# A change to a kernel

A Trainium2 kernel in raw Bass. Each change is traced through the code before it is run; then its result is given, and at the end why.

## The inputs

From the reference program:

~~~python
kernel_name = 'mk_macaron_d1_jaxref_r8_e16eb8'
_drawn_inputs = setup_inputs
def setup_inputs(seed: int=0):
    np.random.seed(seed)
    _w = jnp.asarray
    def _L0_attn_setup():
        import jax, jax.numpy as jnp
        import numpy as np
        B, S, E, H, G = (2, 256, 256, 16, 4)
        D = E // H
        key = jax.random.key(seed)
        ks = jax.random.split(key, 7)
        scale = 1.0 / np.sqrt(E)
        x = jax.random.normal(ks[0], (B, S, E), dtype=jnp.float32)
        Wq = jax.random.normal(ks[1], (H, E, D), dtype=jnp.float32) * scale
        bq = jax.random.normal(ks[2], (H, D), dtype=jnp.float32) * 0.02
        Wk = jax.random.normal(ks[3], (G, E, D), dtype=jnp.float32) * scale
        bk = jax.random.normal(ks[4], (G, D), dtype=jnp.float32) * 0.02
        Wv = jax.random.normal(ks[5], (G, E, D), dtype=jnp.float32) * scale
        bv = jax.random.normal(ks[6], (G, D), dtype=jnp.float32) * 0.02
        return {'x': x, 'Wq': Wq, 'bq': bq, 'Wk': Wk, 'bk': bk, 'Wv': Wv, 'bv': bv}
    _L0_attn_in = _L0_attn_setup()
    def _L0_ffn_setup():
        import jax, jax.numpy as jnp
        import numpy as np
        D_MODEL = 256
        D_EXPERT = 1024
        EPS = 1e-08
        def ternary_quant(w):
            scale = jnp.mean(jnp.abs(w)) + EPS
            q = jnp.clip(jnp.round(w / scale), -1.0, 1.0) * scale
            return w + jax.lax.stop_gradient(q - w)
        key = jax.random.key(seed)
        k_x, k_up, k_gate, k_down = jax.random.split(key, 4)
        std_in = 1.0 / np.sqrt(D_MODEL)
        std_exp = 1.0 / np.sqrt(D_EXPERT)
        return {'x': jax.random.normal(k_x, (4, 256, D_MODEL), dtype=jnp.float32), 'W_up': jax.random.normal(k_up, (D_EXPERT, D_MODEL), dtype=jnp.float32) * std_in, 'W_gate': jax.random.normal(k_gate, (D_EXPERT, D_MODEL), dtype=jnp.float32) * std_in, 'W_down': jax.random.normal(k_down, (D_MODEL, D_EXPERT), dtype=jnp.float32) * std_exp}
    _L0_ffn_in = _L0_ffn_setup()
    _d = {'L0_attn_x': _L0_attn_in['x'], 'L0_attn_Wq': _L0_attn_in['Wq'], 'L0_attn_bq': _L0_attn_in['bq'], 'L0_attn_Wk': _L0_attn_in['Wk'], 'L0_attn_bk': _L0_attn_in['bk'], 'L0_attn_Wv': _L0_attn_in['Wv'], 'L0_attn_bv': _L0_attn_in['bv'], 'L0_ffn_W_up': _L0_ffn_in['W_up'], 'L0_ffn_W_gate': _L0_ffn_in['W_gate'], 'L0_ffn_W_down': _L0_ffn_in['W_down']}
    _x0 = _d['L0_attn_x']
    _d['L0_attn_x'] = jax.random.normal(jax.random.fold_in(jax.random.key(seed), 1), (16, 256, 256), dtype=_x0.dtype)
    del _x0
    return _d
def setup_inputs(seed=0):
    import zlib
    import numpy as np
    out = dict(_drawn_inputs(seed))
    spreads = {}
    factors = {'L0_attn_bq': 8.0, 'L0_attn_bk': 8.0}
    for name, (base, spread) in spreads.items():
        noise = np.random.default_rng([zlib.crc32(name.encode()), seed]).standard_normal(out[name].shape)
        drawn = base * np.exp(spread * noise) if base else spread * noise
        out[name] = jnp.asarray(drawn.astype(out[name].dtype))
    for name, factor in factors.items():
        out[name] = (out[name] * factor).astype(out[name].dtype)
    return out
~~~

## The kernel

This version passes the check below. Parts that the changes do not touch are left out, as marked.

~~~python
from contextlib import ExitStack
import concourse.bass as bass
from concourse import mybir
P = 128
ALU = mybir.AluOpType
ACT = mybir.ActivationFunctionType
AXX = mybir.AxisListType.X
F32 = mybir.dt.float32
F16 = mybir.dt.float16
U32 = mybir.dt.uint32
I32 = mybir.dt.int32
RMAX = bass.bass_isa.ReduceOp.max
# ... lines 13 to 16 left out
MAX_UNIT = 4096.0
EXPONENT_BITS = 0x7F800000
RSQRT_GUESS = 0x5F3759DF
RSTD_STEPS = 12
def macaron_block(nc, x_in, Wq, bq, Wk, bk, Wv, bv, W_up, W_gate, W_down, out):
    NB, S, D = x_in.shape
    H, _, DH = Wq.shape
    G = Wk.shape[0]
    HPG = H // G
# ... lines 26 to 28 left out
    TC = 512
    TT = TC // P
    NC = NB * S // TC
    BC = TC // S
    QT = S // P
    NT = NC * TT
    HH = H // 2
    VW = 32
# ... lines 37 to 41 left out
    with ExitStack() as ctx:
        def sb(name, shape, dt=F32):
            return ctx.enter_context(nc.sbuf_tensor(name, shape, dt))
        def sem(name):
            return ctx.enter_context(nc.semaphore(name))
# ... lines 47 to 65 left out
        bq_col = sb("bq_col", [P, 2])
# ... lines 67 to 73 left out
        mv = sb("mv", [P, TT, 2])
        var = sb("var", [P, TT])
        rstd = sb("rstd", [P, TT])
        newton = sb("newton", [P, 2, TT])
        xn = sb("xn", [P, TT, D])
# ... lines 79 to 87 left out
        q_hi = sb("q_hi", [P, 2, TC], F16)
        q_lo = sb("q_lo", [P, 2, TC], F16)
# ... lines 90 to 92 left out
        q_st = sb("q_st", [P, 2, H, TC], F16)
        k_st = sb("k_st", [P, 2, G, TC], F16)
        k_mx = sb("k_mx", [P, 2, G, TC], F16)
        val = sb("val", [P, 2, TT, G, VW])
        rowmax = sb("rowmax", [P, 2, QT, H])
        sm_out = sb("sm_out", [P, 2, P + S], F16)
        mx_hi = sb("mx_hi", [HH, 2, S], F16)
        mx_32 = sb("mx_32", [HH, 2, S])
        mx_lo = sb("mx_lo", [HH, 2, S], F16)
        o_rec = sb("o_rec", [P, 2, H])
        o_norm = sb("o_norm", [P, 2, D])
        bank = [ctx.enter_context(nc.psum_tensor(f"bank{i}", [P, 512], F32)) for i in range(8)]
# ... lines 105 to 110 stand in the diff
        const_ready = sem("const_ready")
        pool_self = sem("pool_self")
        abs_ready = sem("abs_ready")
        wsum_ready = sem("wsum_ready")
        dve_self = sem("dve_self")
        tern_ready = sem("tern_ready")
        wtr_ready = sem("wtr_ready")
        wT_ready = sem("wT_ready")
        most_ready = sem("most_ready")
        bound_ready = sem("bound_ready")
# ... lines 121 to 126 stand in the diff
        silu_ready, hid_ready = sem("silu_ready"), sem("hid_ready")
        hh_ready, hl_ready = sem("hh_ready"), sem("hl_ready")
        acc_ready, res_done = sem("acc_ready"), sem("res_done")
        xT_ready = sem("xT_ready")
        qkv_ready = sem("qkv_ready")
        qkv_hi, qkv_lo = sem("qkv_hi"), sem("qkv_lo")
        vT_ready, vtr_ready, val_ready = sem("vT_ready"), sem("vtr_ready"), sem("val_ready")
        scr_written = sem("scr_written")
        st_loaded = [sem(f"st_loaded{n}") for n in range(2)]
        sm_ready, sm_done = sem("sm_ready"), sem("sm_done")
        mxT_ready, mx_ready, mxlo_ready = sem("mxT_ready"), sem("mx_ready"), sem("mxlo_ready")
        mx_loaded = [sem(f"mx_loaded{n}") for n in range(2)]
        st_ready, exp_done, prob_ready = sem("st_ready"), sem("exp_done"), sem("prob_ready")
        pv_ready, oT_ready = sem("pv_ready"), sem("oT_ready")
        otr_ready, rec_ready, onorm_ready = sem("otr_ready"), sem("rec_ready"), sem("onorm_ready")
        xadd_done = sem("xadd_done")
        out_done = sem("out_done")
        dve_passed, pe_passed, pool_passed = sem("dve_passed"), sem("pe_passed"), sem("pool_passed")
        N_SCR, N_ST = 4, 12
# ... lines 146 to 148 left out
        def _(sp):
# ... lines 150 to 171 left out
            def write_scratch(c, par):
                sp.wait_ge(qkv_lo, 3 * c + 3)
                for part, k_part, q_part in ((0, k_hi, q_hi), (1, k_lo, q_lo)):
                    sp.dma_start(k_scr[par, part].rearrange("g d t -> (g d) t"),
                                 k_part[G * DH:P, :]).then_inc(scr_written, 16)
                    sp.dma_start(q_scr[par, part].rearrange("(m h) d t -> (h d) m t", m=2),
                                 q_part[:, :, :]).then_inc(scr_written, 16)
            def read_scratch(c, par):
                sp.wait_ge(scr_written, 16 * N_SCR * (c + 1))
                for n, (q_part, k_part) in enumerate(((0, 0), (1, 0), (0, 1), (1, 1))):
                    rows = slice(n * DH, (n + 1) * DH)
                    for dst, scr, part in ((k_mx, k_scr, k_part), (k_st, k_scr, k_part), (q_st, q_scr, q_part)):
                        sp.dma_start(dst[rows, par, :, :],
                                     scr[par, part].rearrange("h d t -> d h t")).then_inc(st_loaded[par], 16)
            def load_max(b, k, half):
                par, seq = k // 2 % 2, k % 2
                sp.wait_ge(mxlo_ready, 2 * b + half + 1)
                heads, cols = slice(half * HH, (half + 1) * HH), slice(seq * S, (seq + 1) * S)
                sp.dma_start(q_st[64:65, par, heads, cols], mx_hi[:, half, :]).then_inc(mx_loaded[half], 16)
                sp.dma_start(q_st[65:66, par, heads, cols], mx_lo[:, half, :]).then_inc(mx_loaded[half], 16)
            def attention_pair(pair, last):
                c0 = 2 * pair
                for k in range(4):
# ... lines 195 to 205 stand in the diff
            write_scratch(0, 0)
            read_scratch(0, 0)
            write_scratch(1, 1)
            read_scratch(1, 1)
            load_max(0, 0, 0)
            load_max(0, 0, 1)
            with sp.Fori(0, NC // 2 - 1) as i:
                attention_pair(i, False)
            attention_pair(NC // 2 - 1, True)
            for c in range(NC):
                sp.wait_ge(res_done, 2 + NT + TT * (c + 1))
                sp.dma_start(out_dram[:, TT * c:TT * (c + 1), :],
                             x[:, TT * c:TT * (c + 1), :]).then_inc(out_done, 16)
            sp.wait_ge(out_done, 16 * NC)
        @block.gpsimd
        def _(pool):
            steps = [0]
            def step(ins):
                steps[0] += 1
                ins.then_inc(pool_self, 1)
# ... lines 226 to 243 left out
            pool.memset(o_norm[:, :, :], 0.0).then_inc(xadd_done, 2)
            pool.wait_ge(xadd_done, 2)
            pool.wait_ge(most_ready, 1)
            pool.partition_all_reduce(qk_bound[:, :], qk_most[:, :], P, RMAX).then_inc(bound_ready, 1)
            def causal(n, par):
                pool.wait_ge(exp_done, 3 * n + 3)
                pool.sem_inc(pool_passed)
                early = prob[:, par, 0:2, :].rearrange("p i (h q) -> p (i h) q", q=S)[:, :, 0:P]
                late = prob[:, par, 2, :].rearrange("p (h q) -> p h q", q=P)
                pool.affine_select(out=early, in_=early, compare_op=ALU.is_ge, fill=0.0, base=0,
                                   pattern=[[0, HPG], [1, P]], channel_multiplier=-1)
                pool.affine_select(out=late, in_=late, compare_op=ALU.is_ge, fill=0.0, base=0,
                                   pattern=[[0, HPG], [1, P]], channel_multiplier=-1).then_inc(prob_ready, 1)
            def max_rest(b, half):
                pool.wait_ge(mx_ready, 2 * b + half + 1)
                if not isinstance(b, int) or b > 0:
                    pool.wait_ge(mx_loaded[half], 32 * b)
                pool.tensor_tensor(mx_lo[:, half, :], mx_32[:, half, :], mx_hi[:, half, :],
                                   ALU.subtract).then_inc(mxlo_ready, 1)
# ... lines 263 to 282 stand in the diff
        @block.scalar
        def _(act):
            def abs_sum(m):
                act.wait_ge(ld_w[m], 16)
                if m:
                    act.wait_ge(abs_ready, m)
                act.activation(w_abs, w_raw[:, m, :], ACT.Abs, accum_out=w_sum[:, m:m + 1]).then_inc(abs_ready, 1)
            def copy_weights(m):
                dst = (wT_up[:, :, :], wT_gate[:, :, :],
                       wT_down[:, :, :].rearrange("p (a n) d -> p a (n d)", a=2))[m]
                for t in range(2):
                    act.wait_ge(wtr_ready, 2 * m + t + 1)
                    act.activation(dst[:, t, :], bank16[2 * m + t], ACT.Copy).then_inc(wT_ready, 1)
            def x_high(n, q, par):
                for d in range(ND):
                    act.wait_ge(tr_ready, 2 * q + d + 1)
                    act.activation(xh[:, par, d, :], TR[d][:, :], ACT.Copy).then_inc(xh_ready, 1)
            def feed_forward(ph):
                def chunk(c, par, nxt):
                    for e in range(NE):
# ... lines 303 to 306 left out
                        act.activation(silu[:, e % 2, :], U[e % 2][:, :], ACT.Silu,
                                       scale=w_scale[:, 0:1]).then_inc(silu_ready, 1)
# ... lines 309 to 319 left out
                with act.Fori(0, NC // 2 - 1) as i:
                    chunk(2 * i + 1, 1, True)
                    chunk(2 * i + 2, 0, True)
                chunk(NC - 1, 1, False)
            def xT_copy(c):
                for d in range(ND):
                    act.wait_ge(tr_ready, 2 * (NC + c) + d + 1)
                    act.activation(xT[:, d, :], MI[d][:, :], ACT.Copy).then_inc(xT_ready, 1)
            def project_high(c):
                act.wait_ge(qkv_ready, 3 * c + 1)
                act.activation(vT[:, :], MI[0][0:G * DH, :], ACT.Identity, bias=bkv_col[0:G * DH, :]).then_inc(vT_ready, 1)
                if not (isinstance(c, int) and c == 0):
# ... lines 332 to 341 stand in the diff
                               MI[1][:, 0:TT * G * DH].rearrange("p (t g d) -> p t g d", t=TT, g=G),
                               ACT.Copy).then_inc(val_ready, 1)
            def max_copy(b, half):
# ... lines 345 to 352 stand in the diff
                    act.wait_ge(st_ready, 3 * n + i + 1)
                    act.activation(prob[:, par, i, :], ST[i][:, :], ACT.Exp,
                                   scale=qk_scale[:, 4:5]).then_inc(exp_done, 1)
            def attention_pair(pair, last):
                c0 = 2 * pair
                for k in range(4):
                    b, odd = 2 * c0 + k, k % 2
                    c, par = c0 + k // 2, k // 2
                    for g in range(G):
# ... lines 362 to 390 stand in the diff
            abs_sum(0)
            abs_sum(1)
            copy_weights(0)
            feed_forward(0)
            attention()
            feed_forward(1)
        @block.vector
        def _(dve):
            steps = [0]
            def step(ins):
                steps[0] += 1
                ins.then_inc(dve_self, 1)
                dve.wait_ge(dve_self, steps[0])
            def scale_of(m):
# ... lines 405 to 407 left out
                dve.tensor_scalar(w_thr[:, m, 0:1], w_scale[:, m:m + 1], 0.5, None, ALU.mult)
                step(dve.tensor_scalar(w_thr[:, m, 1:2], w_scale[:, m:m + 1], -0.5, None, ALU.mult))
            def ternary(m):
                if m:
                    dve.wait_ge(wtr_ready, 2 * m)
                step(dve.tensor_scalar(w_neg, w_raw[:, m, :], w_thr[:, m, 1:2], None, ALU.is_lt))
                dve.scalar_tensor_tensor(out=w_tern[:, :], in0=w_raw[:, m, :], scalar=w_thr[:, m, 0:1],
                                         in1=w_neg, op0=ALU.is_gt, op1=ALU.subtract).then_inc(tern_ready, 1)
            def ln_1(q, t0):
                for t in range(TT):
                    ins = dve.bn_stats(stats[:, t, :], x[:, t0 + t, :])
# ... lines 419 to 424 stand in the diff
                ins.then_inc(ln_mv, 1)
            def ln_3(q):
                dve.wait_ge(ln_mv, q + 1)
                dve.tensor_scalar(var[:, :], mv[:, :, 1], LN_EPS, None, ALU.add).then_inc(ln_rstd, 1)
                dve.wait_ge(ln_rstd, RSTD_STEPS * q + 1)
                dve.tensor_scalar(rstd[:, :].bitcast(U32), var[:, :].bitcast(U32), 1, None,
                                  ALU.logical_shift_right).then_inc(ln_rstd, 1)
                dve.wait_ge(ln_rstd, RSTD_STEPS * q + 2)
                dve.tensor_scalar(rstd[:, :].bitcast(I32), rstd[:, :].bitcast(I32), -1.0, float(RSQRT_GUESS),
                                  ALU.mult, ALU.add).then_inc(ln_rstd, 1)
                for n in range(3):
                    dve.wait_ge(ln_rstd, RSTD_STEPS * q + 3 + 3 * n)
                    dve.tensor_tensor(newton[:, 0, :], var[:, :], rstd[:, :], ALU.mult).then_inc(ln_rstd, 1)
                    dve.wait_ge(ln_rstd, RSTD_STEPS * q + 4 + 3 * n)
                    dve.scalar_tensor_tensor(out=newton[:, 1, :], in0=newton[:, 0, :], scalar=-0.5, in1=rstd[:, :],
                                             op0=ALU.mult, op1=ALU.mult).then_inc(ln_rstd, 1)
                    dve.wait_ge(ln_rstd, RSTD_STEPS * q + 5 + 3 * n)
                    dve.scalar_tensor_tensor(out=rstd[:, :], in0=newton[:, 1, :], scalar=1.5, in1=rstd[:, :],
                                             op0=ALU.add, op1=ALU.mult).then_inc(ln_rstd, 1)
            def ln_4(q, t0):
                dve.wait_ge(ln_rstd, RSTD_STEPS * (q + 1))
                if not (isinstance(q, int) and q == 0):
                    dve.wait_ge(tr_ready, 2 * q)
                for t in range(TT):
                    ins = dve.tensor_scalar(xn[:, t, :], x[:, t0 + t, :], mv[:, t, 0:1], rstd[:, t:t + 1],
                                            ALU.subtract, ALU.mult)
                ins.then_inc(xn_ready, 1)
# ... lines 452 to 515 left out
            def scale_projections():
                dve.wait_ge(ld_attn, 16 * 10)
                step(dve.memset(qk_ends[:, :, :], 0.0))
                for n, op in enumerate((ALU.max, ALU.min)):
# ... lines 520 to 522 left out
                    ins = dve.tensor_copy(qk_ends[G * DH:P, n, 3:4], bkv_col[G * DH:P, :])
                step(ins)
                dve.scalar_tensor_tensor(out=qk_most[:, :], in0=qk_ends[:, 1, :], scalar=-1.0, in1=qk_ends[:, 0, :],
                                         op0=ALU.mult, op1=ALU.max).then_inc(most_ready, 1)
# ... lines 527 to 533 left out
                step(dve.tensor_scalar(qk_scale[:, 2:4], qk_scale[:, 2:4], QK_BOUND, None, ALU.mult))
                step(dve.tensor_tensor(qk_scale[:, 5:6], qk_scale[:, 2:3], qk_scale[:, 3:4], ALU.mult))
                step(dve.reciprocal(qk_scale[:, 6:7], qk_scale[:, 5:6]))
                dve.tensor_scalar(qk_scale[:, 4:5], qk_scale[:, 6:7], float(DH) ** -0.5, None,
                                  ALU.mult).then_inc(attn_w_ready, 1)
                all_q = wq[:, :, :].rearrange("p t n -> p (t n)")
                dve.tensor_scalar(all_q, all_q, qk_scale[:, 2:3], None, ALU.mult)
                dve.tensor_scalar(wkv[:, :, G * DH:P], wkv[:, :, G * DH:P], qk_scale[:, 3:4], None,
                                  ALU.mult).then_inc(attn_w_ready, 1)
# ... lines 543 to 558 stand in the diff
                    dve.tensor_tensor_reduce(sm_out[:, j % 2, 0:P], SM[j % 2][:, 0:P], mask[:, P:S], 1.0, MASKED,
# ... lines 560 to 573 stand in the diff
                    b, odd = 2 * c0 + k, k % 2
# ... lines 575 to 595 stand in the diff
                    dve.wait_ge(res_done, 2 + TT * (c + 1))
                    ln_1(q, TT * c)
# ... lines 598 to 609 stand in the diff
                    attention_pair(i, False)
                attention_pair(NC // 2 - 1, True)
            scale_of(0)
            step(dve.reciprocal(h_unit[:, 1:2], w_scale[:, 0:1]))
            step(dve.tensor_scalar(h_unit[:, 0:1], h_unit[:, 1:2], 0.5, None, ALU.mult))
            ternary(0)
            dve.memset(newton[:, :, :], 0.0).then_inc(res_done, 2)
# ... lines 617 to 621 left out
        def _(pe):
# ... lines 623 to 627 left out
            def weight_transposes(m):
                pe.wait_ge(tern_ready, m + 1)
                for t in range(2):
                    for j in range(8):
                        n, d = (j, t) if m < 2 else (4 * t + j // 2, j % 2)
                        at = n * D + d * P if m < 2 else d * F + n * P
                        ins = pe.transpose(bank16[2 * m + t][:, j * P:(j + 1) * P], w_tern[:, at:at + P], ident16[:, :])
                    ins.then_inc(wtr_ready, 1)
            def x_transposes(q, ready):
                pe.wait_ge(xn_ready, q + 1)
                for d in range(ND):
                    for ready_sem, count in ready[d]:
                        pe.wait_ge(ready_sem, count)
                    for t in range(TT):
                        ins = pe.transpose(TR[d][:, t * P:(t + 1) * P], xn[:, t, d * P:(d + 1) * P], ident32[:, :])
                    ins.then_inc(tr_ready, 1)
            def feed_forward(ph):
                def up_gate(s, e, par):
                    for w, banks, done in ((wT_up, U, u_ready), (wT_gate, GT, g_ready)):
                        if not (isinstance(s, int) and s < 2):
                            pe.wait_ge(silu_ready if w is wT_up else hid_ready, s - 1)
                        for d in range(ND):
                            for part in (xh, xl):
                                ins = pe.matmul(banks[e % 2][:, :], w[:, d, e * P:(e + 1) * P], part[:, par, d, :],
                                                start=(d == 0 and part is xh), stop=(d == ND - 1 and part is xl))
                        ins.then_inc(done, 1)
                def down_half(c, par, t, half):
# ... lines 655 to 657 left out
                    for e in range(half * 4, half * 4 + 4):
                        for part in (hh, hl):
                            ins = pe.matmul(ACC[t % 2][:, 0:D], part[:, par, e, t * P:(t + 1) * P], wT_down[:, e, :],
# ... lines 661 to 689 left out
                with pe.Fori(0, NC // 2 - 1) as i:
                    chunk(2 * i + 1, 1, True, True)
                    chunk(2 * i + 2, 0, True, True)
                chunk(NC - 1, 1, True, False)
                pe.wait_ge(hl_ready, 64 * (ph + 1))
                for t in range(TT):
                    down_half(NC - 1, 1, t, 0)
                    down_half(NC - 1, 1, t, 1)
            def project(c, m):
                w = wkv[:, :, :] if m == 0 else wq[:, :, (m - 1) * P:m * P]
# ... lines 700 to 722 stand in the diff
                    for qt in range(QT):
                        at = seq * S
                        ins = pe.matmul(SM[j % 2][:, qt * P:qt * P + (qt + 1) * P],
                                        q_st[:, par, h, at + qt * P:at + (qt + 1) * P],
                                        k_mx[:, par, g, at:at + (qt + 1) * P], start=True, stop=True)
# ... lines 728 to 735 stand in the diff
                par, seq = k // 2 % 2, k % 2
                if g % 2 == 0:
                    pe.wait_ge(mx_loaded[g // 2], 32 * (b + 1))
                at, heads = seq * S, slice(HPG * g, HPG * (g + 1))
                for i in range(3):
                    if not (isinstance(n, int) and n == 0):
                        pe.wait_ge(exp_done, 3 * n + i - 2)
                    if i < 2:
                        keys, queries = at, q_st[:, par, HPG * g + 2 * i:HPG * g + 2 * i + 2, at:at + S]
                    else:
                        keys, queries = at + P, q_st[:, par, heads, at + P:at + S]
                    pe.matmul(ST[i][:, :], k_st[:, par, g, keys:keys + P], queries,
                              start=True, stop=True).then_inc(st_ready, 1)
            def outputs(n, k, g):
                par, seq = k // 2 % 2, k % 2
                pe.wait_ge(prob_ready, n + 1)
                if not (isinstance(n, int) and n == 0):
                    pe.wait_ge(oT_ready, n)
                for j in range(HPG):
                    rows = slice(VW * j, VW * (j + 1))
                    pe.matmul(PV[rows, 0:S], val[:, par, QT * seq, g, :],
                              prob[:, g % 2, j // 2, (j % 2) * S:(j % 2 + 1) * S], start=True, stop=False,
                              tile_position=(0, VW * j))
                for j in range(HPG):
                    rows = slice(VW * j, VW * (j + 1))
                    ins = pe.matmul(PV[rows, P:S], val[:, par, QT * seq + 1, g, :],
                                    prob[:, g % 2, 2, j * P:(j + 1) * P], start=False, stop=True,
                                    tile_position=(0, VW * j))
                ins.then_inc(pv_ready, 1)
            def output_transposes(b, k, prev):
                pe.wait_ge(oT_ready, G * (b + 1))
                for qt in range(QT):
                    pe.wait_ge(*prev[qt])
                    for g in range(G):
                        ins = pe.transpose(MI[qt][:, g * P:(g + 1) * P], oT[:, k % 2, g, qt * P:(qt + 1) * P], ident32[:, :])
                    ins.then_inc(otr_ready, 1)
            def attention_pair(pair, last):
                c0 = 2 * pair
# ... lines 774 to 833 stand in the diff
            pe.wait_ge(const_ready, 1)
            weight_sum(0)
            weight_sum(1)
            weight_transposes(0)
            feed_forward(0)
            attention()
            feed_forward(1)
# ... lines 841 to 859 left out
~~~

## The check

Each version is built for the chip and then run in the instruction-level simulator with its race detector on. The run must end, and the outputs must be finite and agree with the reference within bounds. A version can fail by a data race, a semaphore race, a deadlock, NaN or inf, wrong values, a read of memory that it has not written, or a refusal by the build. The simulator fills memory that was never written with NaN and refuses most reads of bytes that still belong to an earlier tile. The race detector takes semaphore waits and drains, with what follows from them, as order. Queue order serves between TensorE's matmuls and transposes, except in the row-tile case below; on another engine it does not order a compute instruction's write after an earlier compute instruction's read, whatever the distance. It also counts as data races, when nothing orders them, two engines on one PSUM bank and 32-partition quadrant, reads included; two matmuls from different row tiles of one tiling mode into one bank and quadrant; and two Pool instructions in which different Q7 cores both read or both write the same 16 partitions, the cores being counted from each operand's start partition. A wait on an engine's compute instruction covers its earlier compute instructions. Most reads of SBUF or PSUM bytes last written under another tensor's name are refused, padding included.

## Change 1, to the kernel above

~~~diff
--- before.py
+++ after.py
@@ -105,6 +105,7 @@
         bank16 = [b[:, :].bitcast(F16) for b in bank]
         U, GT, ACC, TR = bank[0:2], bank[2:4], bank[4:6], bank[6:8]
         SM, ST, PV, MI = bank[0:2], bank[2:5], bank[5], bank[6:8]
+        MT = PV[:, S:2 * S]
         ld_w = [sem(f"ld_w{m}") for m in range(3)]
         ld_x0, ld_x1, ld_xr = sem("ld_x0"), sem("ld_x1"), sem("ld_xr")
         ld_attn = sem("ld_attn")
@@ -121,6 +122,7 @@
         attn_w_ready = sem("attn_w_ready")
         ln_stats, ln_mv, ln_rstd = sem("ln_stats"), sem("ln_mv"), sem("ln_rstd")
         xn_ready = sem("xn_ready")
+        xn_centred = sem("xn_centred")
         tr_ready = sem("tr_ready")
         xh_ready, xl_ready = sem("xh_ready"), sem("xl_ready")
         u_ready, g_ready = sem("u_ready"), sem("g_ready")
@@ -195,11 +197,11 @@
                     b, odd = 2 * c0 + k, k % 2
                     c, par = c0 + k // 2, k // 2
                     for g in range(G):
-                        if g in (1, 3) and not (last and k == 3):
+                        if g in (0, 2) and not (last and k == 3):
                             load_max(b + 1, k + 1, g // 2)
+                        if odd and g == 1 and not last:
+                            write_scratch(c + 2, par)
                         if odd and g == 2 and not last:
-                            write_scratch(c + 2, par)
-                        if odd and g == 3 and not last:
                             sp.wait_ge(st_ready, 3 * G * (b + 1))
                             read_scratch(c + 2, par)
             sp.wait_ge(const_ready, 3)
@@ -263,20 +265,40 @@
             def attention_pair(pair, last):
                 c0 = 2 * pair
                 for k in range(4):
-                    b = 2 * c0 + k
+                    b, odd = 2 * c0 + k, k % 2
                     for g in range(G):
                         end = last and k == 3
-                        if not (end and g == 3):
-                            causal(4 * b + g + 1, (g + 1) % 2)
-                        if g in (1, 3) and not end:
+                        if g in (0, 2) and not end:
                             max_rest(b + 1, g // 2)
-                    for qt in range(QT):
-                        pool.wait_ge(onorm_ready, 2 * b + qt + 3)
-                        tile = x[:, 2 * b + qt, :]
-                        pool.tensor_tensor(tile, tile, o_norm[:, qt, :], ALU.add).then_inc(xadd_done, 1)
+                        if not odd and g == 2 and not last:
+                            scale_chunk(NC + c0 + k // 2 + 2)
+                        if not (end and g >= 2):
+                            causal(4 * b + g + 2, g % 2)
+                        if not odd and g == 1 and not last:
+                            centre_chunk(NC + c0 + k // 2 + 2, TT * (c0 + k // 2 + 2))
+                        if odd and g == 2:
+                            add_outputs(b - 1)
+                    if odd:
+                        add_outputs(b)
+            def add_outputs(b):
+                for qt in range(QT):
+                    pool.wait_ge(onorm_ready, 2 * b + qt + 3)
+                    tile = x[:, 2 * b + qt, :]
+                    pool.tensor_tensor(tile, tile, o_norm[:, qt, :], ALU.add).then_inc(xadd_done, 1)
+            def centre_chunk(q, t0):
+                pool.wait_ge(ln_mv, q + 1)
+                pool.wait_ge(tr_ready, 2 * q)
+                pool.tensor_tensor(xn[:, :, :], x[:, bass.ds(t0, TT), :], mv[:, :, 0:1].to_broadcast([P, TT, D]),
+                                   ALU.subtract).then_inc(xn_centred, 1)
+            def scale_chunk(q):
+                pool.wait_ge(ln_rstd, RSTD_STEPS * (q + 1))
+                pool.wait_ge(xn_centred, q - NC - 1)
+                pool.tensor_tensor(xn[:, :, :], xn[:, :, :], rstd[:, :].unsqueeze(2).to_broadcast([P, TT, D]),
+                                   ALU.mult).then_inc(xn_ready, 1)
             max_rest(0, 0)
             max_rest(0, 1)
             causal(0, 0)
+            causal(1, 1)
             with pool.Fori(0, NC // 2 - 1) as i:
                 attention_pair(i, False)
             attention_pair(NC // 2 - 1, True)
@@ -332,10 +354,10 @@
                     act.wait_ge(scr_written, 16 * N_SCR * c)
                 act.activation(k_hi[G * DH:P, :], MI[0][G * DH:P, :], ACT.Identity,
                                bias=bkv_col[G * DH:P, :]).then_inc(qkv_hi, 1)
-                for m in range(2):
-                    act.wait_ge(qkv_ready, 3 * c + m + 2)
-                    act.activation(q_hi[:, m, :], MI[1 - m][:, :], ACT.Identity,
-                                   bias=bq_col[:, m:m + 1]).then_inc(qkv_hi, 1)
+            def query_high(c, m):
+                act.wait_ge(qkv_ready, 3 * c + m + 2)
+                act.activation(q_hi[:, m, :], MI[1 - m][:, :], ACT.Identity,
+                               bias=bq_col[:, m:m + 1]).then_inc(qkv_hi, 1)
             def val_copy(c, par):
                 act.wait_ge(vtr_ready, c + 1)
                 act.activation(val[:, par, :, :, 0:DH],
@@ -345,8 +367,8 @@
                 act.wait_ge(mxT_ready, 2 * b + half + 1)
                 if not (isinstance(b, int) and b == 0):
                     act.wait_ge(mx_loaded[half], 32 * b)
-                act.activation(mx_hi[:, half, :], MI[0][0:HH, 0:S], ACT.Copy, scale=-1.0 / MAX_UNIT)
-                act.activation(mx_32[:, half, :], MI[0][0:HH, 0:S], ACT.Copy,
+                act.activation(mx_hi[:, half, :], MT[0:HH, :], ACT.Copy, scale=-1.0 / MAX_UNIT)
+                act.activation(mx_32[:, half, :], MT[0:HH, :], ACT.Copy,
                                scale=-1.0 / MAX_UNIT).then_inc(mx_ready, 1)
             def exps(n, par):
                 for i in range(3):
@@ -362,29 +384,32 @@
                         n, end = 4 * b + g, last and k == 3
                         act.wait_ge(pv_ready, n + 1)
                         act.activation(oT[:, odd, g, :], PV[:, 0:S], ACT.Copy).then_inc(oT_ready, 1)
-                        if odd and g == 3 and not last:
-                            val_copy(c + 2, par)
-                        if g == 3 and not end:
-                            max_copy(b + 1, 1)
-                        if not (end and g == 3):
-                            exps(n + 1, (g + 1) % 2)
-                        if odd and not last:
-                            if g == 0:
+                        if g in (0, 2) and not end:
+                            max_copy(b + 1, g // 2)
+                        if not (end and g >= 2):
+                            exps(n + 2, g % 2)
+                        if not last:
+                            if not odd and g == 3:
                                 xT_copy(c + 2)
-                        if g == 1 and not end:
-                            max_copy(b + 1, 0)
-                        if odd and not last:
-                            if g == 1:
+                            if odd and g == 0:
                                 project_high(c + 2)
+                                query_high(c + 2, 0)
+                            if odd and g == 1:
+                                query_high(c + 2, 1)
+                            if odd and g == 3:
+                                val_copy(c + 2, par)
             def attention():
                 act.wait_ge(attn_w_ready, 3)
                 for c in range(2):
                     xT_copy(c)
                     project_high(c)
+                    query_high(c, 0)
+                    query_high(c, 1)
                     val_copy(c, c)
                 max_copy(0, 0)
                 max_copy(0, 1)
                 exps(0, 0)
+                exps(1, 1)
                 with act.Fori(0, NC // 2 - 1) as i:
                     attention_pair(i, False)
                 attention_pair(NC // 2 - 1, True)
@@ -419,6 +444,8 @@
                 ins.then_inc(ln_stats, 1)
             def ln_2(q):
                 dve.wait_ge(ln_stats, q + 1)
+                if not (isinstance(q, int) and q == 0):
+                    dve.wait_ge(xn_ready, q)
                 dve.sem_inc(dve_passed)
                 for t in range(TT):
                     ins = dve.bn_aggr(mv[:, t, :], stats[:, t, :])
@@ -543,16 +570,16 @@
                 dve.tensor_scalar(bq_col[:, :], bq_col[:, :], qk_scale[:, 2:3], None, ALU.mult)
                 dve.tensor_scalar(bkv_col[G * DH:P, :], bkv_col[G * DH:P, :], qk_scale[G * DH:P, 3:4], None,
                                   ALU.mult).then_inc(attn_w_ready, 1)
-            def project_low(c):
+            def key_low(c):
                 dve.wait_ge(qkv_hi, 3 * c + 1)
                 dve.scalar_tensor_tensor(out=k_lo[G * DH:P, :], in0=MI[0][G * DH:P, :], scalar=bkv_col[G * DH:P, :],
                                          in1=k_hi[G * DH:P, :], op0=ALU.add, op1=ALU.subtract).then_inc(qkv_lo, 1)
-                for m in range(2):
-                    dve.wait_ge(qkv_hi, 3 * c + m + 2)
-                    dve.scalar_tensor_tensor(out=q_lo[:, m, :], in0=MI[1 - m][:, :], scalar=bq_col[:, m:m + 1],
-                                             in1=q_hi[:, m, :], op0=ALU.add, op1=ALU.subtract).then_inc(qkv_lo, 1)
-            def row_max(n, seq_par, g):
-                for j in range(HPG):
+            def query_low(c, m):
+                dve.wait_ge(qkv_hi, 3 * c + m + 2)
+                dve.scalar_tensor_tensor(out=q_lo[:, m, :], in0=MI[1 - m][:, :], scalar=bq_col[:, m:m + 1],
+                                         in1=q_hi[:, m, :], op0=ALU.add, op1=ALU.subtract).then_inc(qkv_lo, 1)
+            def row_max(n, seq_par, g, heads=range(HPG)):
+                for j in heads:
                     h = HPG * g + j
                     dve.wait_ge(sm_ready, HPG * n + j + 1)
                     dve.sem_inc(dve_passed)
@@ -560,14 +587,17 @@
                                              ALU.add, ALU.max, rowmax[:, seq_par, 0, h:h + 1])
                     dve.tensor_tensor_reduce(sm_out[:, j % 2, P:P + S], SM[j % 2][:, P:P + S], mask[:, :], 1.0, MASKED,
                                              ALU.add, ALU.max, rowmax[:, seq_par, 1, h:h + 1]).then_inc(sm_done, 1)
-            def normalise(b, qt):
-                heads = MI[qt][:, :].rearrange("p (h w) -> p h w", w=VW)
-                dve.wait_ge(otr_ready, 2 * b + qt + 1)
-                dve.reciprocal(o_rec[:, qt, :], heads[:, :, DH]).then_inc(rec_ready, 1)
-                dve.wait_ge(rec_ready, 2 * b + qt + 1)
-                dve.wait_ge(xadd_done, 2 * b + qt + 1)
-                dve.tensor_tensor(o_norm[:, qt, :].rearrange("p (h d) -> p h d", d=DH), heads[:, :, 0:DH],
-                                  o_rec[:, qt, :].unsqueeze(2).to_broadcast([P, H, DH]), ALU.mult).then_inc(onorm_ready, 1)
+            def normalise(b):
+                heads = [MI[qt][:, :].rearrange("p (h w) -> p h w", w=VW) for qt in range(QT)]
+                for qt in range(QT):
+                    dve.wait_ge(otr_ready, 2 * b + qt + 1)
+                    dve.reciprocal(o_rec[:, qt, :], heads[qt][:, :, DH]).then_inc(rec_ready, 1)
+                for qt in range(QT):
+                    dve.wait_ge(rec_ready, 2 * b + qt + 1)
+                    dve.wait_ge(xadd_done, 2 * b + qt + 1)
+                    dve.tensor_tensor(o_norm[:, qt, :].rearrange("p (h d) -> p h d", d=DH), heads[qt][:, :, 0:DH],
+                                      o_rec[:, qt, :].unsqueeze(2).to_broadcast([P, H, DH]),
+                                      ALU.mult).then_inc(onorm_ready, 1)
             def attention_pair(pair, last):
                 c0 = 2 * pair
                 for k in range(4):
@@ -575,21 +605,28 @@
                     c = c0 + k // 2
                     q = NC + c + 2
                     for g in range(G):
-                        if not (last and (k == 3 or (k == 2 and g == 3))):
-                            row_max(4 * (b + 1) + g + 1, (k + 1 + (g + 1) // 4) % 2, (g + 1) % 4)
+                        lead = (4 * b + g + 6, (k + (g + 6) // 4) % 2, (g + 2) % 4)
+                        ahead = not (last and (k == 3 or (k == 2 and g >= 2)))
+                        if ahead:
+                            row_max(*lead, range(0, 2))
                         if not odd and not last:
                             if g == 0:
                                 ln_1(q, TT * (c + 2))
+                                ln_2(q)
                             if g == 1:
-                                ln_2(q)
-                            if g == 2:
                                 ln_3(q)
-                            if g == 3:
-                                ln_4(q, TT * (c + 2))
-                        if odd and g == 1 and not last:
-                            project_low(c + 2)
-                    for qt in range(QT):
-                        normalise(b, qt)
+                        if odd and not last:
+                            if g == 0:
+                                key_low(c + 2)
+                                query_low(c + 2, 0)
+                            if g == 1:
+                                query_low(c + 2, 1)
+                        if odd and g == 2:
+                            normalise(b - 1)
+                        if ahead:
+                            row_max(*lead, range(2, HPG))
+                        if odd and g == 3:
+                            normalise(b)
             def attention():
                 for c in range(2):
                     q = NC + c
@@ -598,12 +635,12 @@
                     ln_2(q)
                     ln_3(q)
                     ln_4(q, TT * c)
-                    project_low(c)
+                    key_low(c)
+                    query_low(c, 0)
+                    query_low(c, 1)
                 dve.wait_ge(const_ready, 2)
-                for g in range(G):
-                    row_max(g, 0, g)
-                row_max(G, 1, 0)
-                dve.wait_ge(mx_ready, 2)
+                for n in range(6):
+                    row_max(n, n // G, n % G)
                 dve.wait_ge(val_ready, 2)
                 dve.memset(o_rec[:, 0, 0:1], 0.0).then_inc(onorm_ready, 2)
                 with dve.Fori(0, NC // 2 - 1) as i:
@@ -700,23 +737,24 @@
                 for d in range(ND):
                     ins = pe.matmul(MI[m % 2][:, :], w[:, d, :], xT[:, d, :], start=(d == 0), stop=(d == ND - 1))
                 ins.then_inc(qkv_ready, 1)
-            def project_all(c):
+            def project_first(c):
                 pe.wait_ge(xT_ready, 2 * c + 2)
                 project(c, 0)
                 project(c, 1)
+            def project_last(c):
                 pe.wait_ge(qkv_lo, 3 * c + 1)
                 project(c, 2)
-            def val_transposes(c):
+            def val_transposes(c, last_reader):
                 pe.wait_ge(vT_ready, c + 1)
-                pe.wait_ge(qkv_lo, 3 * c + 2)
+                pe.wait_ge(*last_reader)
                 pe.sem_inc(pe_passed)
                 for t in range(TT):
                     ins = pe.transpose(MI[1][:, t * G * DH:(t + 1) * G * DH], vT[:, t * P:(t + 1) * P],
                                        ident32[0:G * DH, 0:G * DH])
                 ins.then_inc(vtr_ready, 1)
-            def max_scores(n, k, g):
+            def max_scores(n, k, g, heads=range(HPG)):
                 par, seq = k // 2 % 2, k % 2
-                for j in range(HPG):
+                for j in heads:
                     h = HPG * g + j
                     if not (isinstance(n, int) and n == 0 and j < 2):
                         pe.wait_ge(sm_done, HPG * n + j - 1)
@@ -728,8 +766,10 @@
                     ins.then_inc(sm_ready, 1)
             def max_transposes(b, k, half):
                 pe.wait_ge(sm_done, H * b + HH * (half + 1))
+                if not (isinstance(b, int) and b == 0 and half == 0):
+                    pe.wait_ge(mx_ready, 2 * b + half)
                 for qt in range(QT):
-                    ins = pe.transpose(MI[0][0:HH, qt * P:(qt + 1) * P], rowmax[:, k % 2, qt, half * HH:(half + 1) * HH],
+                    ins = pe.transpose(MT[0:HH, qt * P:(qt + 1) * P], rowmax[:, k % 2, qt, half * HH:(half + 1) * HH],
                                        ident32[:, :])
                 ins.then_inc(mxT_ready, 1)
             def scores(n, b, k, g):
@@ -774,60 +814,59 @@
                 for k in range(4):
                     b, odd = 2 * c0 + k, k % 2
                     c, par = c0 + k // 2, k // 2
-                    prep = odd and not last
                     for g in range(G):
                         n, end = 4 * b + g, last and k == 3
+                        lead = (n + 6, k + (g + 6) // 4, (g + 2) % 4)
+                        ahead = not (end or (last and k == 2 and g >= 2))
+                        if ahead:
+                            if not odd and g == 2:
+                                pe.wait_ge(st_loaded[1 - par], 16 * N_ST * (pair + par + 1))
+                            max_scores(*lead, range(0, 1))
                         if g == 0 and not odd:
                             pe.wait_ge(val_ready, c + 1)
                         outputs(n, k, g)
-                        if prep and g == 3:
-                            val_transposes(c + 2)
-                        if g == 3 and not end:
-                            if prep:
-                                pe.wait_ge(qkv_lo, 3 * (c + 2) + 3)
-                            pe.wait_ge(mx_ready, 2 * (b + 1) + 1)
-                            max_transposes(b + 1, k + 1, 1)
-                        if not (end or (last and k == 2 and g == 3)):
-                            if g == 3 and not odd:
-                                pe.wait_ge(st_loaded[1 - par], 16 * N_ST * (pair + par + 1))
-                            kk = k + 1 + (g + 1) // 4
-                            max_scores(n + G + 1, kk, (g + 1) % 4)
-                        if not (end and g == 3):
-                            scores(n + 1, b + (g + 1) // 4, k + (g + 1) // 4, (g + 1) % 4)
-                        if prep and g == 0:
-                            x_transposes(NC + c + 2, [[(onorm_ready, 2 * b + 1)], [(onorm_ready, 2 * b + 2)]])
-                        if g == 1 and not end:
-                            if prep:
-                                pe.wait_ge(xT_ready, 2 * (c + 2) + 1)
-                            else:
-                                pe.wait_ge(onorm_ready, 2 * b + 1)
-                            max_transposes(b + 1, k + 1, 0)
-                        if prep and g == 1:
-                            pe.wait_ge(mx_ready, 2 * (b + 1) + 1)
-                            project_all(c + 2)
-                    if last and k == 3:
-                        prev = [(onorm_ready, 2 * b + 1), (onorm_ready, 2 * b + 2)]
-                    else:
-                        prev = [(mx_ready, 2 * (b + 1) + 2), (val_ready, c + 3) if prep else (onorm_ready, 2 * b + 2)]
-                    output_transposes(b, k, prev)
+                        if g in (0, 2) and not end:
+                            max_transposes(b + 1, k + 1, g // 2)
+                        if ahead:
+                            max_scores(*lead, range(1, 2))
+                        if not (end and g >= 2):
+                            scores(n + 2, b + (g + 2) // 4, k + (g + 2) // 4, (g + 2) % 4)
+                        if not last:
+                            if not odd and g == 3:
+                                x_transposes(NC + c + 2, [[(onorm_ready, 2 * b + 1)], [(onorm_ready, 2 * b + 2)]])
+                            if odd and g == 0:
+                                project_first(c + 2)
+                            if odd and g == 1:
+                                project_last(c + 2)
+                            if odd and g == 3:
+                                val_transposes(c + 2, (onorm_ready, 2 * b + 2))
+                        if ahead:
+                            max_scores(*lead, range(2, 3))
+                        if odd and g == 2:
+                            output_transposes(b - 1, k - 1, [(onorm_ready, 2 * b - 1), (onorm_ready, 2 * b)] if last
+                                              else [(qkv_lo, 3 * (c + 2) + 3)] * 2)
+                        if ahead:
+                            max_scores(*lead, range(3, HPG))
+                        if odd and g == 3:
+                            output_transposes(b, k, [(onorm_ready, 2 * b + 1),
+                                                     (onorm_ready, 2 * b + 2) if last else (val_ready, c + 3)])
             def attention():
                 pe.wait_ge(attn_w_ready, 3)
                 pe.wait_ge(res_done, NT + 2)
                 for c in range(2):
                     x_transposes(NC + c, [[(xl_ready, 2 * NC)], [(xl_ready, 2 * NC)]] if c == 0
                                  else [[(qkv_lo, 3)], [(val_ready, 1)]])
-                    project_all(c)
-                    val_transposes(c)
+                    project_first(c)
+                    project_last(c)
+                    val_transposes(c, (qkv_lo, 3 * c + 2))
                 pe.wait_ge(st_loaded[0], 16 * N_ST)
-                for g in range(G):
-                    max_scores(g, 0, g)
-                pe.wait_ge(qkv_lo, 6)
-                max_transposes(0, 0, 0)
-                pe.wait_ge(mx_ready, 1)
-                max_transposes(0, 0, 1)
-                max_scores(G, 1, 0)
+                for n in range(6):
+                    max_scores(n, n // G, n % G)
+                    if n in (2, 4):
+                        max_transposes(0, 0, n // 2 - 1)
                 pe.wait_ge(val_ready, 2)
-                scores(0, 0, 0, 0)
+                for n in range(2):
+                    scores(n, 0, 0, n)
                 with pe.Fori(0, NC // 2 - 1) as i:
                     attention_pair(i, False)
                 attention_pair(NC // 2 - 1, True)
~~~

### Trace

1. The hunks, with NB = 16, S = 256, NC = 8, QT = 2, H = 16, G = 4, HH = 8, HPG = 4.
- New name `MT = PV[:, S:2 * S]`: bank 5, columns 256 to 511.
- New semaphore `xn_centred`.
- SP: `load_max` moves to g = 0, 2, `write_scratch` to g = 1, `read_scratch` to g = 2.
- Pool: `causal` runs two groups ahead; new `centre_chunk` and `scale_chunk` write `xn` from `x`, `mv`, `rstd`; the adds move to odd k.
- ACT: `query_high` is split off.
- ACT: `max_copy` reads `MT` instead of `MI[0]`.
- ACT loop: `max_copy` at g = 0, 2, `exps(n + 2)`; the prologue gains `exps(1, 1)`.
- DVE: `ln_2` waits on `xn_ready`.
- DVE: `key_low` and `query_low` are split; `row_max` takes a head range.
- DVE: `normalise` handles both qt.
- DVE loop: lead n + 6, `ln_4` dropped, `normalise` at odd k.
- DVE prologue: six `row_max`, wait on `mx_ready` removed.
- PE: projection split; `val_transposes` takes its wait as an argument.
- PE: `max_transposes` writes `MT` and waits on `mx_ready`.
- PE loop and prologue reordered.

2. `MT` in the prologue. Bank 5 is `ACC[1]` in the feed-forward; `pe.wait_ge(res_done, NT + 2)` precedes attention. `max_transposes(0, 0, 0)` waits for `sm_done` 8 and writes `MT[0:8, 0:256]`; `max_copy(0, 0)` reads it after `mxT_ready` 1. The second transpose pair waits for `sm_done` 16 and `mx_ready` 1. `outputs(0)` waits for `prob_ready` 1, which follows `exp_done` 3, and `exps(0, 0)` comes after both `max_copy` calls on ACT. The prologue keeps bank 5 to one engine at a time.

3. `MT` in the loop, first trip: pair 0, k = 0, b = 0, g = 0, n = 0.
- PE: `outputs(0, 0, 0)` writes `PV[rows, 0:S]` and ends with `pv_ready` 1.
- ACT: `act.wait_ge(pv_ready, n + 1)`, then `act.activation(oT[:, odd, g, :], PV[:, 0:S], ACT.Copy).then_inc(oT_ready, 1)` reads bank 5 on all four quadrants.
- PE, next: `max_transposes(1, 1, 0)` writes `MT[0:HH, ...]`, bank 5, partitions 0 to 7, quadrant 0.

Does a wait in `max_transposes` cover that copy? The first is `sm_done` ≥ 16·1 + 8·1 = 24. The DVE prologue's six `row_max` calls give 6·4 = 24, none of them behind the `oT` copy. The second is `mx_ready` ≥ 2·1 + 0 = 2, given by `max_copy(0, 1)` in the ACT prologue, which precedes the `oT` copy. No wait on `oT_ready` stands between `outputs` and the transposes. The columns differ (0 to 255 against 256 to 511), but the Trainium skill, "PSUM — Partial Sum Buffer", states that two engines on one bank and quadrant collide even at disjoint columns, and the check counts this as a data race. The PE write and the ACT read both follow `outputs(0)` with nothing between them.

4. The same pair later. At b = 0, g = 2, `max_transposes(1, 1, 1)` waits for `sm_done` 32 (lead group 7, issued at n = 1) and `mx_ready` 3 (the `max_copy` at g = 0); the `oT` copy of n = 2 is again uncovered. At b = 7, g = 0 the values are 136 and 16, both from trips of b = 6. The last case is b = 14, g = 2: `sm_done` 256, `mx_ready` 31, with the same gap.

5. The read of `MT` against the next `outputs`. `max_copy(1, 0)` follows the `oT` copy of n = 0 on ACT. `outputs(1)` waits for `prob_ready` 2 (behind `exps(1, 1)` of the prologue) and `oT_ready` 1. Between them `scores(2, 0, 0, 2)` waits for `mx_loaded[1]` 32 and `exp_done` 4 to 6, all from the prologue. The `sm_done` waits of `max_scores` come from DVE. So the write to `PV[0:32, 0:S]` is unordered with the read of `MT[0:8]`: a second conflict in bank 5, quadrant 0.

6. Can the run stall before step 3? PE prologue: `max_scores(n)` for n = 0 to 5 uses k = 0 and 1, both par 0, behind `st_loaded[0]` 192, paced by `sm_done`. `scores(0)` needs `mx_loaded[0]` 32, from `load_max(0, 0, 0)` after `max_rest(0, 0)`. `scores(1)` needs `exp_done` 1, 2, 3 from `exps(0, 0)`. In the loop, `max_scores(6, 1, 2, range(0, 1))` waits for `sm_done` 23, and `val_ready` 1 is met. Each wait has its producer earlier, so n = 0 is reached.

7. `prob` and `ST`. `exps(n + 2, g % 2)` overwrites the slot that `outputs(n)` read; ACT has passed `pv_ready` n + 1. `scores(n + 2)` waits for `exp_done` 3(n + 2) + i − 2, the read of `ST[i]` by group n + 1. `causal(n + 2)` waits for `exp_done` 3(n + 2) + 3. The skips at `end and g >= 2` agree on PE, ACT and Pool: groups 0 to 63.

8. Staging. At b = 1, `read_scratch(2, 0)` waits for `st_ready` 24, the end of `scores(7)`, which is the last reader of par 0 and is issued at n = 5. `write_scratch(2, 0)` waits for `qkv_lo` 9, reached by `query_low(2, 1)` at g = 1. PE at k = 2, g = 2 waits for `st_loaded[0]` 192·2 = 384, the second load of par 0, before lead group 16. `load_max` writes rows 64 and 65 behind `mxlo_ready`, `mx_ready`, `mxT_ready` and `sm_done`, which cover the `max_scores` reads of those heads.

9. Layer norm on Pool. For q = 10, `centre_chunk` waits for `ln_mv` 11 and `tr_ready` 20, the two waits that guarded `mv` and `xn` around the dropped `ln_4`. `scale_chunk` waits for `ln_rstd` 132 and `xn_centred` 10 − 8 − 1 = 1, the first increment. `ln_2(11)` waits for `xn_ready` 11, given by `scale_chunk(10)`, before rewriting `mv`; `ln_3` follows `ln_mv`, which protects `rstd`. All operands are in SBUF, which Pool may touch. On broadcast operands for Pool the Trainium skill does not say.

10. `MI` banks. `onorm_ready` starts at 2, so `normalise(b − 1)` brings it to 2b + 1 and 2b + 2. For b = 2, `x_transposes` waits for 5 and 6, from `normalise(1)`. `project_first` waits for `xT_ready`, `project_last` for `qkv_lo` 3c + 1. At b = 1, `output_transposes(0)` waits for `qkv_lo` 9, `val_transposes(2)` for `onorm_ready` 4, and `output_transposes(1)` for `onorm_ready` 3 and `val_ready` 3. The removed DVE wait on `mx_ready` belonged to the old use of `MI[0]` by `max_copy`.

11. `o_norm`. `xadd_done` starts at 2; `normalise(1)` waits for 3 and 4, from `add_outputs(0)`, which waits for `onorm_ready` 3 and 4 from `normalise(0)`. Pool issues `add_outputs(0)` at odd g = 2, before DVE reaches `normalise(1)` at g = 3 needs it. The chain has no cycle.

12. Weighing. Steps 6 to 11 close on printed waits, and no space grows beyond one semaphore. Steps 3 and 5 do not close. The first met is the PE transpose into `MT` against the ACT copy of `PV[:, 0:S]` at n = 0, unordered on every schedule; the `max_copy` read against `outputs(1)` follows it. The version is expected to build and then to fail with a data race, a PSUM conflict on bank 5, quadrant 0.

Verdict before the run: it fails with a data race (chance of passing: 3 in 100).

### Result

The version failed with a data race.

~~~text
PsumBankConflict: PSUM bank conflict (core 0): Activation READ(bank5) and the earlier PE WRITE(bank5) both use PSUM bank 5, partitions 0-31, and nothing orders them: the earlier instruction is PE instruction #1245 and engine Activation is only synchronized with PE instructions through #1243.
Prior Instruction I-5409 :  PE Matmult out=[dt.float32@bank5_set+384:[[512, 8], [1, 128]]] in=[dt.float32@ident32_set:[[128, 128], [1, 128]], dt.float32@rowmax_set+48:[[64, 128], [1, 8]]] start_tensor_calc=True stop_tensor_calc=True is_transpose=True tile_size=(128, 32) tile_position=(0, 0)  update:S[mxT_ready]++1
Current Instruction I-1107 : ACT Activation wait:S[pv_ready]>=R[Activation_tmp_1104] out=[dt.float32@shared_set+3072:[[6144, 128], [1, 256]]] in=[dt.float32@bank5_set:[[512, 128], [1, 256]], 0, 1, 0] func=ActivationFunctionType.Copy  update:S[oT_ready]++1
~~~

## Trying a fix

Steps 3 to 5 of the trace found this fault. The message pairs PE transpose #1245, which raises `mxT_ready`, with ACT's `oT` copy in `bank5`; ACT knows PE only through #1243. A repair needs `oT_ready` before the transposes and `mx_ready` before the next `outputs`.

~~~diff
--- before.py
+++ after.py
@@ -825,6 +825,9 @@
                         if g == 0 and not odd:
                             pe.wait_ge(val_ready, c + 1)
+                        if g in (1, 3) and not end:
+                            pe.wait_ge(mx_ready, 2 * (b + 1) + g // 2 + 1)
                         outputs(n, k, g)
                         if g in (0, 2) and not end:
+                            pe.wait_ge(oT_ready, n + 1)
                             max_transposes(b + 1, k + 1, g // 2)
                         if ahead:
~~~

Bank 5 now passes from `outputs(n)` to the `oT` copy, the transposes, `max_copy` and `outputs(n + 1)`, each behind a wait. `max_copy(b + 1, g // 2)` raises `mx_ready` to 2(b + 1) + g // 2 + 1, so g = 1 and 3 ask for the right counts. Both producers need PE work already issued, and `max_copy` also an `mx_loaded` count that PE has already passed in an earlier `scores`, so no cycle is expected. The remaining risk is a fault elsewhere in the reordered pipeline, hidden until now; the other counts recounted from the printed lines close, which favours a pass. Chance of passing: 83 in 100.

The patched version passed the check.

The run confirms that both new waits order bank 5 as the check demands and that no further fault shows; the patched version was not run on a chip. The patch cures the fault, since each wait closes one of the two conflicts. It gives up some overlap: PE holds the transposes until the `oT` copy ends, and `outputs` at g = 1 and 3 until `max_copy` ends. `MT` stays in bank 5. Neither wait was tested alone.

## Why change 1 failed

The rule is in the check and in the Trainium skill, "PSUM — Partial Sum Buffer": two engines on one bank and quadrant collide even at disjoint columns, with an error status and wrong reads. Before the change the transposes wrote `MI[0]`, another bank than that of `PV`, so they needed no order against the `oT` copy. A chip is exposed whenever the two overlap (not run).

The trace in hindsight. Step 3 decided it, and its values, `sm_done` 24 and `mx_ready` 2, hold on recount. The message does not name the trip, but its PE instruction #1245, counted on the kernel, is the second transpose at n = 0. Step 5's second conflict was not reported; it follows from the code. The patched version leaves the Pool code alone and passes, so the builder and simulator accept the broadcast operands left open in step 9. Step 2 rested on left-out lines for the readers of `ACC[1]` behind `res_done`.

To carry over. When a change moves a PSUM tile into spare columns of a bank already in use, list every access to that bank and quadrant by PE, ACT and DVE in loop order. Each pair on different engines must be ordered by semaphore waits or drains and what follows from them, directly or through a chain, since disjoint columns give no protection.
